# A change to a kernel

A Trainium2 kernel in raw Bass. Each change is traced through the code before it is run; then its result is given, and at the end why.

## The inputs

The reference program's inputs, by name, type and shape:

~~~text
x: float32 [3125, 128]
src: int32 [100000]
dst: int32 [100000]
edge_type_4: int32 [100000]
edge_weight: float32 [100000]
L0_gnn_W1w: float32 [128, 128]
L0_gnn_W1b: float32 [128]
L0_gnn_U1w: float32 [128, 128]
L0_gnn_U1b: float32 [128]
L0_gnn_W2w: float32 [128, 128]
L0_gnn_W2b: float32 [128]
L0_gnn_U2w: float32 [128, 128]
L0_gnn_U2b: float32 [128]
L0_gnn_W3w: float32 [128, 128]
L0_gnn_W3b: float32 [128]
L0_gnn_U3w: float32 [128, 128]
L0_gnn_U3b: float32 [128]
L0_gnn_bn_g: float32 [128]
L0_gnn_bn_b: float32 [128]
L0_gnn_m_w0: float32 [128, 128]
L0_gnn_m_b0: float32 [128]
L0_gnn_m_bng: float32 [128]
L0_gnn_m_bnb: float32 [128]
L0_gnn_m_w1: float32 [128, 128]
L0_gnn_m_b1: float32 [128]
L1_gnn_W: float32 [4, 128, 128]
L1_gnn_attn_src: float32 [4, 4, 32]
L1_gnn_attn_dst: float32 [4, 4, 32]
L1_gnn_bias: float32 [128]
L1_gnn_ln_gamma: float32 [128]
L1_gnn_ln_beta: float32 [128]
L2_gnn_q_w: float32 [128, 128]
L2_gnn_q_b: float32 [128]
L2_gnn_k_w: float32 [128, 128]
L2_gnn_v_w: float32 [128, 128]
L2_gnn_out_w: float32 [128, 128]
L2_gnn_out_b: float32 [128]
L2_gnn_g1: float32 [128]
L2_gnn_b1: float32 [128]
L2_gnn_lin1_w: float32 [512, 128]
L2_gnn_lin1_b: float32 [512]
L2_gnn_lin2_w: float32 [128, 512]
L2_gnn_lin2_b: float32 [128]
L2_gnn_g2: float32 [128]
L2_gnn_b2: float32 [128]
L3_gnn_Wm: float32 [257, 128]
L3_gnn_bm: float32 [128]
L3_gnn_W1: float32 [256, 128]
L3_gnn_b1: float32 [128]
L3_gnn_W2: float32 [128, 128]
L3_gnn_b2: float32 [128]
~~~

## The kernel

This version passes the check below. Parts that the changes do not touch are left out, as marked.

~~~python
from contextlib import ExitStack, contextmanager
import concourse.bass as bass
from concourse import mybir
F32 = mybir.dt.float32
F16 = mybir.dt.float16
BF16 = mybir.dt.bfloat16
I32 = mybir.dt.int32
ALU = mybir.AluOpType
ACT = mybir.ActivationFunctionType
AX = mybir.AxisListType
P = 128
N, D, E = 3125, 128, 100000
# ... lines 13 to 15 left out
HALF = 14
BODY = 2 * HALF
TURNS = 28
T = BODY * TURNS
EP = P * T
LAST = E - (P - 1) * T
assert EP >= E and 0 < LAST <= T
RING = 4
LOOPS = T // (RING * HALF)
AHEAD = RING * HALF
assert T == LOOPS * RING * HALF
GROUP = 3
SIZES = [3, 2, 3, 2]
PER_HALF = len(SIZES)
# ... lines 30 to 43 left out
assert (NB - 1) % TOGETHER == 0
BY_SCALAR = (0, 2, 4)
BY_VECTOR = tuple(n for n in range(PLACED) if n not in BY_SCALAR)
assert all(n < PLACED - HOT_LAG for n in BY_SCALAR)
assert PLACED % HOTS == 0 and GROUPS % DEEP == 0 and POOLED % TABS == 0 and sum(SIZES) + PER_HALF == HALF and N == 2 * HALF_N + 1
# ... lines 49 to 58 left out
assert N % ID_ROW == 0
# ... lines 60 to 79 left out
    eng.nop(nofuse=True)
# ... lines 81 to 127 left out
    m.arena = sb("arena", [P, ARENA])
# ... lines 129 to 144 left out
class Arena:
    def __init__(self, m):
        self.m, self.at = m, 0
    def __call__(self, *shape, dt=F32):
# ... lines 149 to 154 left out
        assert self.at <= ARENA, self.at
# ... lines 156 to 162 left out
def setup_phase(nc, m, I):
    with phase(nc, "setup_phase") as sem:
# ... lines 165 to 218 left out
        with nc.Block() as block:
# ... lines 220 to 366 left out
            def _(eng):
# ... lines 368 to 381 left out
                assert step(eng.tensor_copy(dstf, dst)) == S_DSTF
                assert step(eng.tensor_scalar(dst_c, dstf, float(-HALF_N), None, ALU.add)) == S_DSTC
# ... lines 384 to 389 left out
                assert step(eng.tensor_scalar(lane_i, lane_n, -1.0, 0.0, ALU.add, ALU.max)) == S_LANE
# ... lines 391 to 394 left out
                assert step(eng.tensor_tensor(whole, dstf[:, T - 1:T], prev_lastf, ALU.is_equal)) == S_WHOLE
# ... lines 396 to 452 left out
assert NB % BY == 0
# ... lines 454 to 456 left out
assert CLEARING < EARLY <= ZEROED and EARLY - 2 <= GROUPED
SMALL = len(COLUMNS) + 1 + len(ROWS) + 1 + 5 + 1
def grouped(g):
    first = (g // PER_HALF) * HALF + sum(SIZES[:g % PER_HALF]) + g % PER_HALF
    return list(range(first, first + SIZES[g % PER_HALF]))
# ... lines 462 to 465 left out
def layer0_edges(nc, m, I):
    with phase(nc, "layer0_edges") as sem:
# ... lines 468 to 484 left out
        assert A.at <= IDS_AT
        ps = m.psum
        sums = ps[:, 7, 0:GROUP * SLOT].rearrange("p (k c) -> p k c", c=SLOT)
        first = sem("lane_first_row")
# ... lines 489 to 512 left out
        with nc.Block() as block:
# ... lines 514 to 563 left out
            def _(eng):
                eng.indirect_dma_start(out=xr[1][:, HALF - 1, :], out_offset=None, in_=I["x"],
                                       in_offset=bass.IndirectOffsetOnAxis(ap=m.lane_first[:, 0:1], axis=0)).then_inc(first, 16)
# ... lines 567 to 591 left out
            def _(eng):
# ... lines 593 to 602 left out
                eng.wait_ge(first, 16)
# ... lines 604 to 768 left out
    def __init__(self, eng, sem, start=0):
        self.eng, self.sem, self.n = eng, sem, start
# ... lines 771 to 781 left out
    for step in range(len(CHUNKS) + len(stages) - 1):
# ... lines 783 to 785 left out
def layer0_nodes(nc, m, I):
    with phase(nc, "layer0_nodes") as sem:
# ... lines 788 to 790 left out
        assert len(agg) == TABS
# ... lines 792 to 841 left out
        with nc.Block() as block:
# ... lines 843 to 976 left out
            def _(eng):
# ... lines 978 to 997 left out
                    eng.tensor_tensor(rT[:, at:at + n], rT[:, at:at + n], m.xT[:, at:at + n], ALU.mult).then_inc(rx_made, 1)
                def moments(made, x, k):
                    at, n = REALCH[k]
                    eng.wait_ge(made, k + 1)
                    v.put(eng.bn_stats(st_b[:, k, :], x[:, at:at + n]))
                def norm(var, root, scaled, g, b):
                    v.wait()
                    eng.bn_aggr(mv_b, st_b).then_inc(var, 1)
                    eng.wait_ge(root, 1)
                    v.then(eng.reciprocal(sd_b, sd_b))
                    v.then(eng.tensor_tensor(scale, sd_b, c(g), ALU.mult))
                    v.then(eng.tensor_tensor(sd_b, mv_b[:, 0:1], scale, ALU.mult))
                    eng.tensor_tensor(shift, c(b), sd_b, ALU.subtract).then_inc(scaled, 1)
                    eng.wait_ge(scaled, 1)
                for k, (at, n) in enumerate(CHUNKS):
                    f, o, x, u = (t[:, at:at + n] for t in (fT, oT, m.xT, uT))
                    eng.wait_ge(f_made, k + 1)
                    v.then(eng.tensor_tensor(f, f, x, ALU.subtract))
                    v.then(eng.tensor_tensor(f, f, u, ALU.mult))
                    eng.tensor_tensor(o, f, x, ALU.add).then_inc(o_made, 1)
                    moments(o_made, oT, k)
                norm(var1, root1, scale1, "L0_gnn_bn_g", "L0_gnn_bn_b")
                for k in range(NCH):
                    moments(g_made, gT, k)
                norm(var2, root2, scale2, "L0_gnn_m_bng", "L0_gnn_m_bnb")
                def outputs(k):
                    b0, b1 = blocks(k)
                    eng.wait_ge(y_sum, k + 1)
                    eng.tensor_tensor(y[:, b0:b1, :], ps[:, 2 + k % 2, 0:CHUNKS[k][1]].rearrange("p (b f) -> p b f", f=D), m.xN[:, b0:b1, :], ALU.add).then_inc(y_made, 1)
                    eng.wait_ge(y_made, k + 1)
                    for b in range(b0, b1):
                        v.put(eng.bn_stats(st_n[:, b, :], y[:, b, :]))
                    v.wait()
                    for b in range(b0, b1):
                        v.put(eng.bn_aggr(mv_n[:, b, :], st_n[:, b, :]))
                    v.wait()
                    eng.engine_nop().then_inc(varn, 1)
                def norm_behind(k):
                    b0, b1 = blocks(k)
                    eng.wait_ge(rootn, k + 1)
                    v.then(eng.reciprocal(sd_n[:, b0:b1], sd_n[:, b0:b1]))
                    for b in range(b0, b1):
                        v.put(eng.tensor_scalar(m.xN[:, b, :], y[:, b, :], mv_n[:, b, 0:1], sd_n[:, b:b + 1], ALU.subtract, ALU.mult))
                    v.wait()
                    eng.engine_nop().then_inc(x_made, 1)
                def scores(k):
                    for b in range(*blocks(k)):
                        eng.wait_ge(tab_sum, b + 1)
                        if b >= TAB_TILES:
                            eng.wait_ge(stored[b % TAB_TILES], 16 * (b // TAB_TILES))
                        sc = ps[:, 6 + b % 2, 0:2 * RH]
                        eng.tensor_copy(own_scores[b % TAB_TILES], sc[:, 0:RH].rearrange("p (r h) -> p r h", h=H1)).then_inc(tab_e, 1)
                        eng.tensor_copy(ed[:, b, :], sc[:, RH:2 * RH]).then_inc(ed_made, 1)
                in_turns((outputs, None, norm_behind, None, scores))
class LoopSteps(Steps):
    def __init__(self, eng, sem, before):
        Steps.__init__(self, eng, sem)
        self.before = before
    def wait(self):
        self.eng.wait_ge(self.sem, self.before + self.n)
FLOOR = -1e28
COLS = HALF + 1
def maxima_step(eng, step, resets, e, fwd, top, gap):
    n = fwd.shape[1] * COLS
    def flat(t):
        return t.rearrange("p a t -> p (a t)")
    if step == 0:
        return eng.tensor_copy(e[:, :, 0:1], fwd[:, :, HALF:COLS])
    if step == 1:
        return eng.tensor_tensor_scan(flat(fwd), resets[:, 0:n], flat(e), -BIG, ALU.add, ALU.max)
    if step == 2:
        return eng.tensor_tensor_scan(flat(top)[:, ::-1], resets[:, 1:n + 1][:, ::-1], flat(fwd)[:, ::-1], -BIG, ALU.add, ALU.max)
# ... lines 1070 to 1075 stand in the diff
APART = HALF - DIRECT
MASKED1 = REL * APART
IN_PSUM = 6
WEIGHED1 = 2
def layer1_edges(nc, m, I):
    with phase(nc, "layer1_edges") as sem:
        A = Arena(m)
        states = A(2 * HALF * R1)
        rows = [states[:, h * HALF * R1:(h + 1) * HALF * R1].rearrange("p (t f) -> p t f", f=R1) for h in range(2)]
        ed_in = [A(HALF, RH) for _ in range(RING)]
        ed = [A(RH, COLS) for _ in range(2)]
        apart_sb = A(HALF - IN_PSUM, REL * D)
        apart = [apart_sb[:, t, :] if t < HALF - IN_PSUM else m.psum[:, 8 - HALF + t, :] for t in range(HALF)]
        feat = [A(HALF, HS) for _ in range(RING - 1)]
        W = HALF * HS
        feat.append(m.xT[:, 0:W].rearrange("p (t f) -> p t f", f=HS))
        e, fwd, *top = ([m.xT[:, W + k * RH * COLS:W + (k + 1) * RH * COLS].rearrange("p (a t) -> p a t", t=COLS) for k in range(4)]
                        + [A(RH, COLS) for _ in range(2)])
        gap = [A(RH, COLS) for _ in range(2)]
        ex = [m.psum[:, h, 0:RH * COLS].rearrange("p (a t) -> p a t", t=COLS) for h in range(2)]
        sums = [A(RH, COLS) for _ in range(2)]
        weight = [m.psum[:, h, RH * COLS:RH * COLS + APART * H1].rearrange("p (t a) -> p t a", a=H1) for h in range(2)]
        old = m.lane_end[:, 0:REL * D]
        keeps = [A(HALF) for _ in range(2)]
        all_keeps = [A(RH * COLS) for _ in range(RING)]
        resets = [A(RH * COLS + 1) for _ in range(2)]
        hot = [A(HALF, REL) for _ in range(2)]
        idx = [A(HALF, dt=I32) for _ in range(RING)]
        ed_first = A(RH)
        SUM, MAX = REL * D, REL * D + RH
        ed_landed, ed_first_in = [sem(f"dst_scores_landed{k}") for k in range(RING)], sem("first_scores_landed")
        begun, ed_turned = sem("buffers_begun"), sem("dst_scores_turned")
        all_kept = sem("keeps_spread")
        scored, weighed, summed = sem("score_steps"), sem("weight_steps"), sem("sum_steps")
        exped, hot_made, masked, filled = sem("exponentials"), sem("relations_staged"), sem("features_apart"), sem("state_columns_filled")
        direct, carried = sem("last_columns_apart"), sem("running_maxima_carried")
        marks, kept = sem("resets_staged"), sem("keeps_staged")
        staged = [sem(f"indices_staged{k}") for k in range(RING)]
        landed = [sem(f"features_landed{k}") for k in range(RING)]
        stored, rows_free = sem("states_stored"), sem("states_free")
        def nth(i, k):
            return i * RING + k
        def half(i, k):
            return (i + k // RING, k % RING)
        def sums_before(i, k):
            return i * (RING * SUMS1) + (k + 1) * SUMS1
        def weighed_before(i, k):
            return i * (RING * WEIGHED1) + (RING + k) * WEIGHED1
        def masked_before(i, k):
            return i * (RING * MASKED1) + (RING + k) * MASKED1
        def edges(i, k):
            return bass.ds(i * (RING * HALF) + k * HALF, HALF)
        def inner(t):
            return t[:, :, 1:COLS].rearrange("p a t -> p t a")
        with nc.Block() as block:
            @block.sync
            def _(eng):
                def load(i, k):
                    eng.dma_start(ed_in[k % RING], lanes(m.seg_dst)[:, edges(i, k), :]).then_inc(ed_landed[k % RING], 16)
                def turn(i, last):
                    for k in range(RING):
                        hold(eng, ed_turned, 2 * nth(i, k) + 2)
                        if not last:
                            load(i, k + RING)
                        hold(eng, summed, sums_before(i, k) + SUMS1)
                        hold(eng, filled, 2 * nth(i, k) + 4)
                        eng.dma_start(lanes(m.rows1)[:, edges(i, k), :], rows[k % 2]).then_inc(stored, 16)
                        hold(eng, stored, 16 * RING * i + 16 * k + 16)
                        eng.nop().then_inc(rows_free, 1)
                for k in range(RING):
                    load(0, k)
                with eng.Fori(0, LOOPS - 1) as i:
                    turn(i, False)
                turn(LOOPS - 1, True)
            @block.gpsimd
            def _(eng):
                eng.indirect_dma_start(out=ed_first, out_offset=None, in_=m.dst1,
                                       in_offset=bass.IndirectOffsetOnAxis(ap=m.lane_first[:, 0:1], axis=0)).then_inc(ed_first_in, 16)
                with eng.Fori(0, LOOPS) as i:
                    for k in range(RING):
                        hold(eng, staged[k], i + 1)
                        hold(eng, masked, masked_before(i, k) - (RING - 1) * MASKED1)
                        hold(eng, direct, DIRECT * (nth(i, k) + 1))
# ... lines 1159 to 1162 left out
            def _(eng):
# ... lines 1164 to 1175 left out
                def fill(k):
                    eng.activation(rows[k % 2][:, :, SUM:MAX], inner(sums[k % 2]), ACT.Copy).then_inc(filled, 1)
                    eng.activation(rows[k % 2][:, :, MAX:R1], inner(top[k]), ACT.Copy).then_inc(filled, 1)
# ... lines 1179 to 1192 left out
                def exponentials(i, k):
                    hold(eng, landed[k], 16 * HALF * (i + 1))
                    eng.activation(idx[k], m.src_rel[:, edges(i, RING + k)], ACT.Copy).then_inc(staged[k], 1)
                    hold(eng, scored, SCORES1 * nth(i, k) + SCORES1 + 1)
# ... lines 1197 to 1200 left out
                    stage_resets(*half(i, k + 2))
# ... lines 1202 to 1205 left out
                            eng.activation(apart[t][:, r * D:(r + 1) * D], feat[k][:, t, 0:D], ACT.Copy, scale=hot[k % 2][:, t, r:r + 1]).then_inc(masked, 1)
                def turn(i, last):
                    for k in range(RING):
                        eng.wait_ge(hot_made, nth(i, k) + 1)
                        eng.wait_ge(weighed, weighed_before(i, k) + 2)
                        set_apart(i, k, range(APART // 2))
                        if k + 1 < RING or not last:
                            exponentials(*half(i, k + 1))
                        set_apart(i, k, range(APART // 2, APART))
                        hold(eng, summed, sums_before(i, k))
                        if k + AHEAD1 < RING or not last:
                            spread_keeps(*half(i, k + AHEAD1))
                            hold(eng, scored, SCORES1 * nth(i, k + AHEAD1 - 1) + 2)
                            turn_scores(*half(i, k + AHEAD1), ed[(k + AHEAD1 - 1) % 2][:, :, HALF])
                        stage_keeps(*half(i, k + 1))
                        eng.wait_ge(rows_free, nth(i, k) + 1)
                        fill((k - 1) % RING)
                exponentials(0, 0)
                eng.wait_ge(scored, SCORES1 + 2)
                turn_scores(0, 2, ed[1][:, :, HALF])
                with eng.Fori(0, LOOPS - 1) as i:
                    turn(i, False)
                turn(LOOPS - 1, True)
                eng.wait_ge(summed, sums_before(LOOPS, 0))
                fill(RING - 1)
            @block.vector
            def _(eng):
                f = Steps(eng, begun)
                for keeps_of in all_keeps:
                    f.put(eng.memset(keeps_of, 0.0))
                for h in range(2):
                    f.put(eng.memset(resets[h], -BIG))
                    f.put(eng.memset(sums[h], 0.0))
                f.put(eng.memset(e[:, :, 0:1], -BIG))
                f.put(eng.memset(top[RING - 1], -BIG))
                eng.wait_ge(begun, 10)
                eng.engine_nop().then_inc(carried, 1)
                eng.engine_nop().then_inc(rows_free, 3)
                eng.engine_nop().then_inc(scored, 1)
                eng.engine_nop().then_inc(weighed, RING * WEIGHED1)
                eng.engine_nop().then_inc(summed, SUMS1)
                f.then(eng.memset(rows[1][:, HALF - 1, :], 0.0))
                def score(i, k, step):
                    now = e[:, :, 1:COLS]
                    eng.wait_ge(scored, SCORES1 * nth(i, k) + step + 1)
                    if step == 0:
                        eng.wait_ge(ed_turned, 2 * nth(i, k) + 2)
                        eng.wait_ge(all_kept, nth(i, k) + 1)
                        ed_cols = ed[k % 2].rearrange("p a t -> p (a t)")
                        ins = eng.tensor_tensor_scan(ed_cols, all_keeps[k], ed_cols, 0.0, ALU.mult, ALU.add)
                    elif step == 1:
                        eng.wait_ge(landed[k], 16 * HALF * (i + 1))
                        eng.wait_ge(marks, nth(i, k) + 1)
                        ins = eng.tensor_tensor(now, feat[k][:, :, D:HS].rearrange("p t a -> p a t"), ed[k % 2][:, :, 1:COLS], ALU.add)
                    elif step == 2:
                        ins = eng.scalar_tensor_tensor(out=now, in0=now, scalar=0.2, in1=now, op0=ALU.mult, op1=ALU.max)
                    else:
                        if step == 3:
                            eng.wait_ge(carried, nth(i, k) + 1)
                        ins = maxima_step(eng, step - 2, resets[k % 2], e, fwd, top[k], gap[k % 2])
                    ins.then_inc(scored, 1)
                def weigh(i, k, step):
                    if step == 0:
                        eng.wait_ge(exped, nth(i, k) + 1)
                        eng.tensor_reduce(weight[k % 2], ex[k % 2][:, :, 1:APART + 1].rearrange("p (r a) t -> p t a r", a=H1), AX.X, ALU.add).then_inc(weighed, 1)
                    else:
                        eng.wait_ge(weighed, weighed_before(i, k) + 1)
                        by_head = feat[k][:, 0:APART, 0:D].rearrange("p t (a d) -> p t a d", d=D1)
                        eng.tensor_tensor(by_head, by_head, spread(weight[k % 2], 3, [P, APART, H1, D1]), ALU.mult).then_inc(weighed, 1)
                def weigh_apart(i, k):
                    for t in range(APART, HALF):
                        ins = eng.tensor_tensor(apart[t].rearrange("p (r a d) -> p r a d", a=H1, d=D1),
# ... lines 1278 to 1284 stand in the diff
                    eng.wait_ge(rows_free, nth(i, k) + 2)
                    eng.wait_ge(kept, nth(i, k) + 1)
                    eng.wait_ge(all_kept, nth(i, k) + 1)
                    v.put(eng.tensor_tensor(old.rearrange("p (a d) -> p a d", d=D1), before[:, 0:SUM].rearrange("p (a d) -> p a d", d=D1),
                                            ex[h][:, :, 0:1].broadcast_to([P, RH, D1]), ALU.mult))
                    v.wait()
                    v.then(eng.tensor_tensor(ex[h][:, :, 0], ex[h][:, :, 0], sums[1 - h][:, :, HALF], ALU.mult))
                    v.put(eng.tensor_tensor_scan(sums[h].rearrange("p a t -> p (a t)"), all_keeps[k], ex[h].rearrange("p a t -> p (a t)"), 0.0, ALU.mult, ALU.add))
                    for j in range(HALF):
                        if j < APART:
                            eng.wait_ge(masked, masked_before(i, k) + REL * (j + 1))
                        elif j == APART:
                            eng.wait_ge(direct, DIRECT * (RING + nth(i, k) + 1))
# ... lines 1298 to 1324 stand in the diff
def carry_sums(nc, m, states, chunks, heads):
    with phase(nc, f"carry_sums_{heads}") as sem:
        A = Arena(m)
        W, C, H, DH = chunks * P, chunks, heads, P // heads
        R = W + 2 * C * H
        wide = [A(3, P) for _ in range(C)]
        run = [A(3, P + 1) for _ in range(C)]
        ex = [A(2, P) for _ in range(C)]
        add = [A(2, P) for _ in range(C)]
        row = A(R)
        new_max = A(C * H)
        dm = A(2, C * H)
        part = A(W + C * H)
        ps = m.psum
        assert A.at <= KEPT_AT
        kept_in = m.arena[:, KEPT_AT:KEPT_AT + NB * D].rearrange("p (b f) -> p b f", f=D)
        bias = m.rows[:, ROWS.index("L1_gnn_bias"), :]
        row_in, fixed = sem("first_rows_landed"), sem("first_rows_fixed")
        vec = sem("vector_steps")
        wide_made, turned = sem("states_spread"), sem("states_turned")
        exps_of, exped = sem("exponents"), sem("exponentials")
        run_made, back = sem("lanes_summed"), sem("lane_sums_turned")
        merge_of, merge_exp = sem("merge_exponents"), sem("merge_exponentials")
        merged = sem("rows_merged")
        def head(k, t):
            return t.rearrange("p (a d) -> p a d", d=DH)[:, :, 0]
        with nc.Block() as block:
            @block.gpsimd
            def _(eng):
                eng.indirect_dma_start(out=row, out_offset=None, in_=states,
                                       in_offset=bass.IndirectOffsetOnAxis(ap=m.first_end[:, 0:1], axis=0)).then_inc(row_in, 16)
                eng.wait_ge(merged, 1)
                eng.indirect_dma_start(out=states, out_offset=bass.IndirectOffsetOnAxis(ap=m.first_fix[:, 0:1], axis=0),
                                       in_=row, in_offset=None).then_inc(fixed, 16)
                eng.wait_ge(fixed, 16)
            @block.tensor
            def _(eng):
                for c in range(C):
                    eng.wait_ge(wide_made, c + 1)
                    for k in range(3):
                        t = eng.transpose(ps[:, c, k * P:(k + 1) * P], wide[c][:, k, :], m.ident[:, :])
                    t.then_inc(turned, 1)
                for c in range(C):
                    eng.wait_ge(run_made, c + 1)
                    for k in range(3):
                        t = eng.transpose(ps[:, 4 + c, k * P:(k + 1) * P], run[c][:, k, 0:P], m.ident[:, :])
                    t.then_inc(back, 1)
            @block.scalar
            def _(eng):
                for c in range(C):
                    eng.wait_ge(exps_of, c + 1)
                    eng.activation(ex[c], ex[c], ACT.Exp).then_inc(exped, 1)
                eng.wait_ge(merge_of, 1)
                eng.activation(dm, dm, ACT.Exp).then_inc(merge_exp, 1)
            @block.vector
            def _(eng):
                v = Steps(eng, vec)
                end = m.lane_end
                for c in range(C):
                    v.put(eng.tensor_copy(wide[c][:, 0, :], end[:, c * P:(c + 1) * P]))
                    for k in range(2):
                        at = W + k * C * H + c * H
                        v.put(eng.tensor_copy(wide[c][:, 1 + k, :].rearrange("p (a d) -> p a d", d=DH), spread(end[:, at:at + H], 2, [P, H, DH])))
                    v.put(eng.memset(run[c][:, 0:2, 0:1], 0.0))
                    v.put(eng.memset(run[c][:, 2, 0:1], -BIG))
                    v.wait()
                    eng.engine_nop().then_inc(wide_made, 1)
                for c in range(C):
                    eng.wait_ge(turned, c + 1)
                    v.then(eng.tensor_tensor_scan(run[c][:, 2, 1:P + 1], m.whole_neg[:, :], ps[:, c, 2 * P:3 * P], -BIG, ALU.add, ALU.max))
                    v.put(eng.tensor_tensor(ex[c][:, 1, :], ps[:, c, 2 * P:3 * P], run[c][:, 2, 1:P + 1], ALU.subtract))
                    v.then(eng.tensor_tensor(ex[c][:, 0, :], run[c][:, 2, 0:P], m.whole_neg[:, :], ALU.add))
# ... lines 1397 to 1434 left out
def layer1_nodes(nc, m, I):
    with phase(nc, "layer1_nodes") as sem:
# ... lines 1437 to 1455 left out
        assert A.at <= KEPT_AT
# ... lines 1457 to 1616 left out
def layer2_edges(nc, m, I):
    with phase(nc, "layer2_edges") as sem:
# ... lines 1619 to 1640 left out
        exped, filled = sem("exponentials"), sem("state_columns_filled")
# ... lines 1642 to 1646 left out
        def nth(i, k):
            return i * RING + k
        def half(i, k):
            return (i + k // RING, k % RING)
        def edges(i, k):
            return bass.ds(i * (RING * HALF) + k * HALF, HALF)
        with nc.Block() as block:
            @block.sync
            def _(eng):
                def load(i, k):
                    eng.dma_start(q[k % RING], lanes(m.seg_rows)[:, edges(i, k), :]).then_inc(q_in[k % RING], 16)
                def turn(i, last):
                    for k in range(RING):
# ... lines 1660 to 1662 left out
                        hold(eng, sums_made, nth(i, k) + 2)
# ... lines 1664 to 1668 left out
                with eng.Fori(0, LOOPS - 1) as i:
                    turn(i, False)
                turn(LOOPS - 1, True)
            @block.gpsimd
            def _(eng):
                eng.indirect_dma_start(out=q[RING - 1][:, HALF - 1, :], out_offset=None, in_=m.query2,
                                       in_offset=bass.IndirectOffsetOnAxis(ap=m.lane_first[:, 0:1], axis=0)).then_inc(q_first, 16)
                with eng.Fori(0, LOOPS) as i:
                    for k in range(RING):
                        hold(eng, staged[k], i + 1)
                        hold(eng, free[k], i + 1)
                        for j in range(HALF):
                            eng.indirect_dma_start(out=kv[k][:, j, :], out_offset=None, in_=m.table2,
                                                   in_offset=bass.IndirectOffsetOnAxis(ap=idx[k][:, j:j + 1], axis=0)).then_inc(landed[k], 16)
            @block.scalar
            def _(eng):
                def stage_marks(k, at):
                    eng.activation(resets[k % 2][:, 0:H2 * COLS].rearrange("p (a t) -> p a t", t=COLS)[:, :, 1:COLS],
                                   spread(m.reset[:, at], 1, [P, H2, HALF]), ACT.Copy).then_inc(marks, 1)
                    eng.activation(all_keeps[k % 2][:, :, 1:COLS], spread(m.keep[:, at], 1, [P, D, HALF]), ACT.Copy).then_inc(marks, 1)
                for k in range(RING):
                    eng.activation(idx[k], m.src[:, k * HALF:(k + 1) * HALF], ACT.Copy).then_inc(staged[k], 1)
                def keep_query(i, k, before):
                    eng.activation(by_edge[:, 0, :], before, ACT.Copy).then_inc(last_kept, 1)
                    eng.wait_ge(q_in[k], 16 * i + 16)
                    eng.wait_ge(last_kept, i * RING + k + 1)
                    eng.activation(by_edge[:, 1:COLS, :], q[k], ACT.Copy).then_inc(in_psum, 1)
                eng.wait_ge(begun, 7)
                for k in range(2):
                    stage_marks(k, edges(0, k))
                eng.wait_ge(q_first, 16)
                keep_query(0, 0, q[RING - 1][:, HALF - 1, :])
                def turn(i, last):
                    for k in range(RING):
                        h = k % 2
                        hold(eng, landed[k], 16 * HALF * (i + 1))
                        eng.activation(idx[k], m.src[:, edges(i, RING + k)], ACT.Copy).then_inc(staged[k], 1)
                        hold(eng, scores_made, nth(i, k) + 2)
                        eng.activation(ex[h], gap[h], ACT.Exp, scale=-1.0).then_inc(exped, 1)
                        stage_marks(k, edges(i, k + 2))
                        if k + 1 < RING or not last:
                            keep_query(*half(i, k + 1), by_edge[:, HALF, :])
                        hold(eng, olds_made, nth(i, k) + 1)
                        eng.activation(keeps[h], m.keep[:, edges(i, k)], ACT.Copy).then_inc(kept, 1)
                        eng.wait_ge(rows_free, i * RING + k + 1)
                        eng.activation(rows[h][:, :, SUM:MAX], gap[h][:, :, 1:COLS].rearrange("p a t -> p t a"), ACT.Exp, scale=-1.0).then_inc(filled, 1)
                        eng.activation(rows[h][:, :, MAX:R2], top[h][:, :, 1:COLS].rearrange("p a t -> p t a"), ACT.Copy).then_inc(filled, 1)
                with eng.Fori(0, LOOPS - 1) as i:
                    turn(i, False)
                turn(LOOPS - 1, True)
            @block.vector
            def _(eng):
                f = Steps(eng, begun)
                for h in range(2):
                    f.put(eng.memset(resets[h], -BIG))
                    f.put(eng.memset(all_keeps[h], 0.0))
                f.put(eng.memset(fwd, -BIG))
                f.put(eng.memset(rows[1][:, HALF - 1, 0:MAX], 0.0))
                f.put(eng.memset(rows[1][:, HALF - 1, MAX:R2], -BIG))
                f.wait()
                for k in range(RING):
                    eng.engine_nop().then_inc(free[k], 1)
                eng.engine_nop().then_inc(rows_free, 2)
                eng.engine_nop().then_inc(scores_made, 1)
                eng.engine_nop().then_inc(olds_made, 1)
                eng.engine_nop().then_inc(sums_made, 1)
                def score(i, k, step):
                    if step:
                        eng.wait_ge(scored, step)
                    else:
                        hold(eng, scores_made, nth(i, k) + 1)
                        eng.sem_clear(scored)
                    if step == 0:
                        eng.wait_ge(in_psum, i * RING + k + 1)
                        eng.wait_ge(marks, 2 * RING * i + 2 * k + 2)
                        ins = eng.tensor_tensor_scan(query, all_keeps[k % 2].rearrange("p f t -> p (f t)"), query, 0.0, ALU.mult, ALU.add)
                    elif step == 1:
                        eng.wait_ge(landed[k], 16 * HALF * (i + 1))
                        ins = eng.tensor_tensor(prod, by_edge[:, 1:COLS, :], kv[k][:, :, 0:D], ALU.mult)
                    elif step == 2:
                        ins = eng.tensor_reduce(e[:, :, 1:COLS].rearrange("p a t -> p t a"), prod.rearrange("p t (a d) -> p t a d", d=D2), AX.X, ALU.add)
# ... lines 1750 to 1756 stand in the diff
                    row, before = rows[h], rows[1 - h][:, HALF - 1, :]
                    eng.wait_ge(exped, i * RING + k + 1)
                    eng.wait_ge(rows_free, i * RING + k + 1)
                    v.put(eng.tensor_tensor(row[:, :, 0:D].rearrange("p t (a d) -> p t a d", d=D2),
                                            kv[k][:, :, D:2 * D].rearrange("p t (a d) -> p t a d", d=D2),
                                            spread(ex[h][:, :, 1:COLS].rearrange("p a t -> p t a"), 3, [P, HALF, H2, D2]), ALU.mult))
                    v.put(eng.tensor_tensor(old[:, 0:SUM].rearrange("p (a d) -> p a d", d=D2), before[:, 0:SUM].rearrange("p (a d) -> p a d", d=D2),
                                            ex[h][:, :, 0:1].broadcast_to([P, H2, D2]), ALU.mult))
                    v.then(eng.tensor_tensor(old[:, SUM:MAX], before[:, SUM:MAX], ex[h][:, :, 0], ALU.mult))
                    eng.nop(nofuse=True).then_inc(free[k], 1)
                    eng.nop(nofuse=True).then_inc(olds_made, 1)
                    eng.wait_ge(kept, i * RING + k + 1)
                    eng.wait_ge(filled, 2 * RING * i + 2 * k + 2)
                    for j in range(HALF):
                        v.wait()
                        v.put(eng.scalar_tensor_tensor(out=row[:, j, 0:MAX], in0=row[:, j - 1, 0:MAX] if j else old, scalar=keeps[h][:, j:j + 1],
                                                       in1=row[:, j, 0:MAX], op0=ALU.mult, op1=ALU.add))
                        if scores and 2 <= j < 2 + SCORES2:
                            score(*half(i, k + 1), j - 2)
                    v.wait()
                    eng.nop(nofuse=True).then_inc(sums_made, 1)
                    assert v.n == SUMS2
                for step in range(SCORES2):
                    score(0, 0, step)
                with eng.Fori(0, LOOPS - 1) as i:
                    for k in range(RING):
                        add_up(i, k)
                for k in range(RING):
                    add_up(LOOPS - 1, k, scores=k + 1 < RING)
                f.then(eng.tensor_copy(m.lane_end[:, 0:R2], rows[1][:, HALF - 1, :]))
def layer2_nodes(nc, m, I):
    with phase(nc, "layer2_nodes") as sem:
        A = Arena(m)
        st = A(NB, R2)
        big = A(4 * NP)
        q, y = (big[:, j * NP:(j + 1) * NP].rearrange("p (b f) -> p b f", f=D) for j in range(2))
        aT, sT = (big[:, j * NP:(j + 1) * NP] for j in range(2, 4))
        kvn = A(NB, 2 * D)
        hid = [kvn[:, 8 * k:8 * k + 8, :].rearrange("p b f -> p (b f)").rearrange("p (j n) -> p j n", j=FF) for k in range(2)]
        out = kvn[:, 16:20, :].rearrange("p b f -> p (b f)").rearrange("p (a b f) -> p a b f", a=2, f=D)
        own = A(NB, H2)
        top = A(NB, H2)
        ex = A(2, NB * H2)
        den = A(NB, H2)
        st_b = A(len(REALCH), 6)
        mv_b = A(2)
        sd_b, scale, shift = A(1), A(1), A(1)
        st_n = A(NB, 6)
        mv_n = A(NB, 2)
        sd_n = A(NB)
        ps = m.psum
        SUM, MAX = D, D + H2
        aN = st[:, :, 0:D]
        bT = aT
        def c(name):
            k = COLUMNS.index(name)
            return m.cols[:, k:k + 1]
        NCH = len(CHUNKS)
        state_in = [sem(f"states_landed{k}") for k in range(NCH)]
        own_in = [sem(f"own_rows_landed{k}") for k in range(NCH)]
        vec = sem("vector_steps")
        expo, exped = sem("exponents"), sem("exponentials")
        a_made, a_t, a_k = sem("values_made"), sem("values_turned"), sem("values_kept")
        o_sum, s_made = sem("output_summed"), sem("sum_made")
        var1, root1, scale1, b_made = sem("variance1"), sem("root1"), sem("scale1"), sem("normed1")
        l1_sum, hid_made, leaky, l2_sum, s2_made = sem("hidden_summed"), sem("hidden_made"), sem("hidden_leaky"), sem("second_summed"), sem("sum2_made")
        var2, root2, scale2, b2_made = sem("variance2"), sem("root2"), sem("scale2"), sem("normed2")
        n_t, y_made = sem("normed_turned"), sem("y_made")
        varn, rootn, x_made = sem("node_variance"), sem("node_root"), sem("x_made")
        x_t, x_k = sem("x_turned"), sem("x_kept")
        t_sum, t_made = sem("table_summed"), sem("table_made")
        stored = [sem(f"table_stored{k}") for k in range(2)]
# ... lines 1829 to 2039 left out
def layer3_edges(nc, m, I):
    with phase(nc, "layer3_edges") as sem:
# ... lines 2042 to 2076 left out
        with nc.Block() as block:
# ... lines 2078 to 2171 left out
            def _(eng):
                def block_sums(g, n, first=False, last=False):
                    for p, part in enumerate(part_cols):
                        for c, w in CHOPS:
                            t = eng.matmul(found[:, c:c + w], part[:, bass.ds(g * (TOGETHER * D) + n * D, D)],
                                           hot_cols[:, bass.ds(g * (TOGETHER * BATCH) + n * BATCH + c, w)],
                                           start=(first and p == 0), stop=(last and n == TOGETHER and p == 2))
# ... lines 2179 to 2182 left out
                with eng.Fori(1, TURNS) as i:
                    eng.wait_ge(hot_made, i * NB - NB + 1)
                    block_sums(0, 0, first=True)
# ... lines 2186 to 2198 left out
            def _(eng):
# ... lines 2200 to 2218 left out
                def half(i, h, n, before, hots):
                    eng.wait_ge(scanned, 2 * i + h + 1)
                    eng.wait_ge(landed[h], 16 * before)
                    eng.wait_ge(scaled, 2 * i + h + 1)
                    eng.tensor_tensor(by_edge[:, 1:n + 1, :], feat[h][:, 0:n, :], by_edge[:, 1:n + 1, :], ALU.add).then_inc(summed, 1)
                    eng.tensor_copy(by_edge[:, 0, :], maxima[1 - h][:, :, HALF]).then_inc(carried, 1)
                    if n < HALF:
                        eng.wait_ge(turned, i + 1)
                        eng.wait_ge(vals_staged, i + 1)
                        for j in range(n, HALF):
                            s = h * HALF + j
                            eng.scalar_tensor_tensor(out=by_edge[:, j + 1, :], in0=m.edge_w[:, :], scalar=act_vals[:, s:s + 1],
                                                     in1=rows_found[:, j - n, :], op0=ALU.mult, op1=ALU.add).then_inc(found_summed, 1)
                    for hot_of in hots[:1]:
                        one_hot(*hot_of)
                    eng.wait_ge(spread_out[h], i + 1)
                    eng.wait_ge(carried, 2 * i + h + 1)
                    eng.wait_ge(summed, 2 * i + h + 2)
                    if n < HALF:
                        eng.wait_ge(found_summed, i * FOUND + 1)
                    eng.wait_ge(turned_back[h], i)
                    eng.tensor_tensor_scan(maxima[h].rearrange("p f t -> p (f t)"), resets[h].rearrange("p f t -> p (f t)"),
                                           msg, -BIG, ALU.add, ALU.max).then_inc(scanned, 1)
                    for hot_of in hots[1:]:
                        one_hot(*hot_of)
                EARLY = HALF - 1
                eng.wait_ge(ids_made, 1)
                half(0, 0, HALF, HALF, [(1, b) for b in range(EARLY)])
                split()
                half(0, 1, HALF, HALF, [(1, b) for b in range(EARLY, NB)])
                with eng.Fori(1, TURNS - 1) as i:
                    half(i, 0, HALF, i * HALF + HALF, [(i + 1, b) for b in range(EARLY)])
                    half(i, 1, HALF - FOUND, i * (HALF - FOUND) + HALF, [(i + 1, b) for b in range(EARLY, NB)])
                last = TURNS - 1
                half(last, 0, HALF, last * HALF + HALF, [])
                half(last, 1, HALF - FOUND, last * (HALF - FOUND) + HALF, [])
                eng.wait_ge(scanned, 2 * TURNS + 1)
                f.then(eng.tensor_copy(m.lane_end[:, 0:D], maxima[1][:, :, HALF]))
def layer3_nodes(nc, m, I, result):
    with phase(nc, "layer3_nodes") as sem:
# ... lines 2259 to 2279 left out
        with nc.Block() as block:
# ... lines 2281 to 2336 left out
            def _(eng):
# ... lines 2338 to 2346 left out
                def root(k):
                    first, last = blocks(k)
                    eng.wait_ge(varn, k + 1)
                    eng.activation(sd_n[:, first:last], mv_n[:, first:last, 1], ACT.Sqrt, bias=m.eps[:, 0:1]).then_inc(rootn, 1)
# ... lines 2351 to 2423 left out
    arrays, I, outs = {}, {}, []
# ... lines 2425 to 2427 left out
        I[name] = nc.dram_tensor(f"in_{name}_dram", a.shape, _mybir.dt.from_np(a.dtype), kind="ExternalInput").ap()
# ... lines 2429 to 2435 left out
~~~

## The check

Each version is built for the chip and then run in the instruction-level simulator with its race detector on. The run must end, and the outputs must be finite and agree with the reference within bounds. A version can fail by a data race, a semaphore race, a deadlock, NaN or inf, wrong values, a read of memory that it has not written, or a refusal by the build. The simulator fills memory that was never written with NaN and refuses most reads of bytes that still belong to an earlier tile.

## Change 1, to the kernel above

~~~diff
--- before.py
+++ after.py
@@ -1070,6 +1070,8 @@
     return eng.scalar_tensor_tensor(out=gap, in0=top, scalar=FLOOR, in1=e, op0=ALU.max, op1=ALU.subtract)
 SCORES1 = 3 + 3
 AHEAD1 = 3
+WEIGH_AT, SCORE_AT = 3, 7
+assert SCORE_AT + SCORES1 <= HALF
 OLD1 = 3
 SUMS1 = OLD1 + HALF
 DIRECT = 3
@@ -1278,7 +1280,7 @@
                                                 spread(feat[k][:, t, 0:D].rearrange("p (a d) -> p a d", d=D1), 1, [P, REL, H1, D1]),
                                                 spread(ex[k % 2][:, :, t + 1].rearrange("p (r a) -> p r a", a=H1), 3, [P, REL, H1, D1]), ALU.mult)
                         ins.then_inc(direct, 1)
-                def add_up(i, k, scores=True):
+                def add_up(i, k, scores=True, weighs=True):
                     v = LoopSteps(eng, summed, sums_before(i, k))
                     h = k % 2
                     row, before = rows[h], rows[1 - h][:, HALF - 1, :]
@@ -1298,27 +1300,26 @@
                         v.wait()
                         v.put(eng.scalar_tensor_tensor(out=row[:, j, 0:SUM], in0=row[:, j - 1, 0:SUM] if j else old, scalar=keeps[h][:, j:j + 1],
                                                        in1=apart[j], op0=ALU.mult, op1=ALU.add))
-                        if scores and j < SCORES1:
-                            score(*half(i, k + 2), j)
                         if j == 1:
                             weigh_apart(i, k)
-                        if scores and j >= HALF - 2:
-                            weigh(*half(i, k + 2), j - (HALF - 2))
+                        if weighs and WEIGH_AT <= j < WEIGH_AT + WEIGHED1:
+                            weigh(*half(i, k + 1), j - WEIGH_AT)
+                        if scores and SCORE_AT <= j < SCORE_AT + SCORES1:
+                            score(*half(i, k + 2), j - SCORE_AT)
                     v.wait()
                     assert v.n == SUMS1
                 for k in range(2):
                     for step in range(SCORES1):
                         score(0, k, step)
-                for k in range(2):
-                    for step in range(WEIGHED1):
-                        weigh(0, k, step)
+                for step in range(WEIGHED1):
+                    weigh(0, 0, step)
                 for k in range(RING):
                     add_up(0, k)
                 with eng.Fori(1, LOOPS - 1) as i:
                     for k in range(RING):
                         add_up(i, k)
                 for k in range(RING):
-                    add_up(LOOPS - 1, k, scores=k + 2 < RING)
+                    add_up(LOOPS - 1, k, scores=k + 2 < RING, weighs=k + 1 < RING)
                 eng.wait_ge(filled, 2 * nth(LOOPS, 0) + 2)
                 f.then(eng.tensor_copy(m.lane_end[:, 0:R1], rows[1][:, HALF - 1, :]))
 KEPT_AT = ARENA - NB * D
@@ -1750,7 +1751,7 @@
                     else:
                         ins = maxima_step(eng, step - 3, resets[k % 2], e, fwd, top[k % 2], gap[k % 2])
                     ins.then_inc(scores_made if step == SCORES2 - 1 else scored, 1)
-                def add_up(i, k, scores=True):
+                def add_up(i, k, scores=True, weighs=True):
                     eng.sem_clear(summed)
                     v = Steps(eng, summed)
                     h = k % 2
~~~

### Trace

1. Hunks in order.
   - Hunk 1 adds `WEIGH_AT, SCORE_AT = 3, 7` and an assert on `SCORE_AT + SCORES1`.
   - Hunk 2 adds the parameter `weighs` to layer 1's `add_up`.
   - Hunk 3 moves `weigh` from half n+2 at j = 12, 13 to half n+1 at j = 3, 4. It moves `score` of half n+2 from j = 0..5 to j = 7..12. The prologue weighs only half 0, and the last turn passes `weighs=k + 1 < RING`. It touches `weight`, `ex` (PSUM banks 0 and 1), `feat`, `e`, `fwd`, `top`, `gap`, `ed`, and the semaphores `weighed`, `scored`, `exped`.
   - Hunk 4 adds an unused `weighs` to layer 2's `add_up`.

2. Constants. HALF = 14, APART = 11, SCORES1 = 6, WEIGHED1 = 2, SUMS1 = 17, LOOPS = 784 // 56 = 14. The assert is 7 + 6 = 13 <= 14, so it holds. Layer 2's body never reads `weighs`, and its callers pass `scores` at most. Neither affects the machine.

3. Coverage of halves, numbering half n = 4i + k.
   - Weighs: the prologue does 0; `add_up(n)` does n+1. In the last turn k = 0, 1, 2 weigh k = 1, 2, 3 and k = 3 does none. All 56 halves are weighed once, in order.
   - Scores: the prologue does 0 and 1; `add_up(n)` does n+2; the last turn does so for k = 0, 1. These are also complete.
   - `half(i, 4)` gives (i+1, 0), so the register expression stays a valid one.

4. Counts of `weighed`. It starts at `RING * WEIGHED1` = 8. `weighed_before` is 8 + 2n. Half 0 brings 9 and 10; step 1 waits for 9; the scalar waits for 10. In `add_up(0)`, half 1 brings 11 and 12, and scalar turn 1 waits for 12. In `add_up(27)`, half 28 brings 65 and 66, and turn 28 waits 66. At the end half 55 reaches 120, equal to the wait of turn 55. Could step 0 of n+1 increment before step 1 of n has landed? `add_up(n)` at j = 0 waits `masked` of half n, which the scalar produces only after `weighed_before + 2`, so no.

5. Deadlock at the start. Scalar: `exponentials(0, 0)` needs `scored` 7, given by the prologue scores of half 0. The prologue's half 1 needs its `carried` value 2; its increment is not printed outside the initial one, being in left-out lines, but these prologue scores are unchanged and still precede every weigh. Then `weigh(0, 0, ·)` waits `exped` 1 and the scalar enters turn 0 with `weighed` 10. It sets apart t = 0..4 and runs `exponentials(1)`, needing `scored` 13, which the prologue gives. So `add_up(0)` at j = 3 meets `exped` 2 after consuming only t = 0..3. The split `range(APART // 2)` = 0..4 covers those four.

6. Deadlock in a middle trip n.
   - Scalar turn n begins after `weigh(n)`, at j = 4 of `add_up(n-1)`.
   - Its `exponentials(n+1)` holds `scored` at 6(n+1)+7, now reached at j = 12 of `add_up(n-1)` rather than j = 5. Does `add_up(n-1)` through j = 12 need anything of turn n? It needs `masked` and `kept` of half n-1, and `exped` n+1 for `weigh(n)`: all from turn n-1 or earlier.
   - In turn n-1 both `set_apart` calls come before `hold(eng, scored, ...)`. For turn n that hold is 6(n+2)+2, step 0 of half n+2, now at j = 7 of `add_up(n)`. By then `add_up(n)` needs t = 0..7 only, and all eleven were issued before the hold. No cycle there.
   - The rest of turn n (`turn_scores`, `stage_keeps`, `fill`) follows j = 7 of `add_up(n)` and is asked for by `add_up(n+1)`.

7. Could `add_up(n)` start wait for something delayed past it? `rows_free` n+2 with initial 3 needs n-1 stores, halves up to n-2. Store n-2 needs `filled` 2n, the end of turn n-1. Turn n-1 holds on step 0 of half n+1, at j = 7 of `add_up(n-1)`, and on `rows_free` n, older still. This closes.

8. Inputs of the moved `score(n+2)`: `ed_turned` 2(n+2)+2 and `all_kept` n+3 come from turn n-1 (`AHEAD1` = 3); `marks` for half n+2 from `exponentials(n)`, in turn n-1. `landed` for half n+2 needs gathers held on `masked` and `direct` of half n-2. All lie earlier than `add_up(n)` at j = 7. `carried` n+3 is met at j = 10. Its scalar or other source is left out.

9. Does `add_up(n)` still have `ex` ready? It reads `ex[h][:, :, 0:1]` and prints no `exped` wait, so earlier the wait in `weigh` supplied the order. `weigh(n, step 0)` now waits `exped` n+1 in `add_up(n-1)` at j = 3, or in the prologue for n = 0. That precedes every `ex` read of `add_up(n)` in Vector order, `weigh_apart` included.

10. Overwrite of `ex` and `weight`. `weigh(n+1)` reads `ex[(n+1) % 2]`. The next scalar writer, `exponentials(n+3)`, is in turn n+2, whose start is gated by `weighed` of n+2. Against `add_up(n)`'s own reads of `ex[n % 2]`, `exponentials(n+2)` now also waits for j = 12 of `add_up(n)`, through `scored`. The j = 7 step was issued after `v.wait()` on the sums, so the scan has completed; for `weigh_apart` the explicit hold may be in left-out lines, but Vector issued it at j = 1 and the scalar writes later than before. `weight[n % 2]` is rewritten by `weigh(n+2)` in `add_up(n+1)`, after the `masked` waits of half n proved its multiply done.

11. PSUM banks. The Trainium skill's PSUM page says two engines on one bank and quadrant at once collide, even at disjoint columns. At j = 3, 4 Vector uses bank (n+1) % 2. The scalar's work after `exponentials(n+1)` touches `apart` at t = 8..10, which is banks 2..4, until turn n+1. Turn n+1 waits both weigh steps before `exponentials(n+2)` on bank n % 2. While that runs Vector is at j = 13 (`apart[13]`, bank 7) or in `add_up(n+1)` up to the `exped` wait at j = 3, on bank (n+1) % 2 and, in `weigh_apart`, banks 5..7. Disjoint.

12. Other buffers under the shift.
    - `gap[n % 2]`: written at step 5 of half n+2 in `add_up(n)`; its reader `exponentials(n)` was observed through `exped` n+1 in `add_up(n-1)`.
    - `top[(n+2) % 4]`: `fill(n-2)` in turn n-1 finished before `rows_free` n+2.
    - `ed[(n+1) % 2]`: `turn_scores(n+3)` follows `scored` 6(n+2)+2, after all of half n+1.
    - `feat`: half n+1 has landed, as its score saw, and its re-gather waits `masked`, after the weighing.
    - `resets[n % 2]`: restaged after `scored` of half n, awaited by `marks`.

13. Same-engine dependence: the Vector page warns that program order does not make a read after write safe. `weigh` step 1 waits `weighed_before + 1`, each score step waits `scored`, and each sum step does `v.wait()`. The moved code keeps all three.

14. Last turn. Scalar turn 55 sets half 55 apart after `weighed` 120, given by `add_up(54)`. With k = 3 it skips `exponentials`. For k = 0 it holds step 0 of half 54, scored in `add_up(52)`. For k >= 1 that hold is skipped.

15. Weighing. No fault was found. The riskiest new access is `weigh(n+1)` reading `ex` inside `add_up(n)` at j = 3. It closes by `eng.wait_ge(exped, nth(i, k) + 1)`, met from t = 0..4 set apart before `exponentials`. What remains is the left-out guards, which the change asks to hold only over later accesses. The forecast is a pass.

Verdict before the run: it passes the check (chance of passing: 89 in 100).

### Result

The version failed with a data race.

~~~text
RaceCondition: Single-core race (core 0)
WRITE(arena) without proper synchronization with prior op READ(arena) which is Activation instruction #1667, but this WRITE is only synchronized with Activation instructions through #1666.
Prior Instruction I-4739 : ACT Activation wait:S[layer1_edges_states_free]>=R[Activation_tmp_4580] out=[dt.float32@arena_set+8128:[[35040, 128], [544, 14], [1, 16]]] in=[dt.float32@arena_set+27953:[[35040, 128], [1, 14], [15, 16]], 0, 1, 0] func=ActivationFunctionType.Copy  update:S[layer1_edges_state_columns_filled]++1
Current Instruction I-5601 : DVE TensorScalarPtr wait:S[layer1_edges_sum_steps]>=36 out=[dt.float32@arena_set+27952:[[35040, 128], [1, 240]]] in=[dt.float32@arena_set+28460:[[35040, 128], [1, 240]], 0, dt.float32@psum_set+512:[[4096, 128], [1, 240]]] op0=AluOpType.mult reverse0=False op1=AluOpType.add reverse1=False apply_transpose=False is_tensor_scalar_addr=False is_scalar_tensor_tensor=True is_tensor_tensor_scan=True negate_second_output=False  update:S[layer1_edges_sum_steps]++1
~~~

## Trying a fix

The Vector scan waits `summed` 36 = 34 + 2, so it is half 1 writing `sums[1]`, with `all_keeps[1]` and PSUM bank 1 as inputs. The reader, ACT #1667, is the first copy of `fill(RING - 1)` in scalar turn 0, reading `sums[1]`. `add_up(n)` asks `rows_free` n+2, which orders it after `fill(n-2)` through a store only from n = 2; the initial 3 satisfies half 1. Formerly `weigh(n+2)` in `add_up(n)` waited for `exponentials(n+2)`, issued after turn n's fill. The moved `weigh(*half(i, k + 1), j - WEIGH_AT)` waits only for turn n's exponentials, which precede it. The repair must order the scan after `fill(n-2)`: `filled` at 2n. Waiting in `add_up` keeps the move. Half 3's `top[3]` write is already covered by `weigh(2)` at j = 3.

~~~diff
--- before.py
+++ after.py
@@ -1286,4 +1286,5 @@
                     row, before = rows[h], rows[1 - h][:, HALF - 1, :]
                     eng.wait_ge(rows_free, nth(i, k) + 2)
+                    eng.wait_ge(filled, 2 * nth(i, k))
                     eng.wait_ge(kept, nth(i, k) + 1)
                     eng.wait_ge(all_kept, nth(i, k) + 1)
~~~

Two increments per fill, beginning with half -1, make 2n the count after `fill(n-2)`; half 1 therefore waits for 2. That fill ends turn n-1, whose latest need is score step 0 at j = 7 of `add_up(n-1)`, so no cycle appears. Half 0 waits for 0, as layer 3 does with `turned_back`. Later increments follow on the same engine. The main risk is another order that the old weigh supplied to left-out lines; a pass is expected. Chance of passing: 85 in 100.

The patched version passed the check.

The run confirms that ordering the half 1 scan after the preset-time fill removes the race and exposes no second fault; the patched version was not run on a chip. The patch cures the fault for the check. From n = 2 on it repeats what `rows_free` gives. At n = 1 it stands before the two `OLD1` steps ahead of the scan and counts the `top` copy too, so there it orders slightly more than the reported pair needs.

## Why change 1 failed

The rule comes from the message: a write must be ordered after an earlier read by another engine. Before the change, `exped` 3, asked at j = 12 of `add_up(0, 0)`, did this.

By the code a chip likely keeps correct values (not run): that fill copies placeholders, and `fill(1)` in turn 2 rewrites those columns before half 1 is stored, since that store holds `filled` 6.

On a chip. Only the checker objects to this; by the code and the pages no harm to the result on a chip follows (not run).

The trace in hindsight. Step 9 saw that the wait in `weigh` "supplied the order", but asked only about `ex`. It did not ask which other scalar work `exped` n+3 had covered at the end of `add_up(n)`. Step 12 is the list of shifted buffers, and `sums` is missing from it, although `fill` prints `inner(sums[k % 2])` and the scan prints `sums[h]`.

Step 7 had the needed arithmetic: `rows_free` n+2 with 3 preset needs n-1 stores. At n = 1 that is none. The step used the count for deadlock only and tried no n = 1.

Step 12's reason for `top`, "finished before `rows_free` n+2", is false at n = 1 for the same cause. In the failing version `top[3]` is protected there by `exped` 3, met at j = 3 before `score` runs; the patched version's `filled` 2 covers it as well. Step 15's pass falls with these. The counts in steps 3, 4 and 14 stand on recount.

To carry over. When a wait is moved later or lowered by one trip, list all work that its producer queue finishes before that increment, and for each buffer of that work which the waiting engine touches afterwards, find another order that covers it. Test the first trips with the preset semaphore values, where a free-slot count may order nothing.
